# A change to a kernel

A Trainium2 kernel in Tile for eight cores. Each change is traced through the code before it is run; then its result is given, and at the end why.

## The kernel

This version passes the check below.

~~~python
from concourse import mybir
F32 = mybir.dt.float32
BF = mybir.dt.bfloat16
F32R = mybir.dt.float32r
ET = mybir.EngineType
ALU = mybir.AluOpType
ACTF = mybir.ActivationFunctionType
AX = mybir.AxisListType
T = 74
TP = 80
NR = 8
D = 256
CAP = 185
CW = 186
ST = (93, 92)
S0 = (0, 93)
NEG = -1.0e30
EPS = 1e-5
def input_shard_spec():
    e = ("core_a", "core_b", "hbm")
    return {
        "x": (e, None, None, None),
        "L0_ffn_w12": (e, None, None),
        "L0_ffn_w3": (e, None, None),
    }
def kernel(tc, ins, outs):
    nc = tc.nc
    V, A, P, G, SP = nc.vector, nc.scalar, nc.tensor, nc.gpsimd, nc.sync
    out = outs[0][:, :, :]
    ins = {k: v[tuple(slice(None) for _ in v.shape)] for k, v in ins.items()}
    with tc.sbuf_pool(name="const", bufs=1) as cp, tc.psum_pool(name="ptr", bufs=2) as ptr, \
            tc.psum_pool(name="pf", bufs=5) as pf, \
            tc.psum_pool(name="pw", bufs=1) as pwm, \
            tc.manual_schedule(engines={ET.PE, ET.Activation, ET.DVE}):
        def sb(shape, dt, name):
            return cp.tile(shape, dt, name=name)
        def pst(cols):
            return ptr.tile([128, cols], F32, name="tr")
        def psf(cols):
            return pf.tile([128, cols], F32, name="f")
        def pairs(ap):
            return ap.bitcast(F32)
        def asel(t_ap, pattern, op, fill, base, cm):
            G.affine_select(out=t_ap, in_=t_ap, pattern=pattern, compare_op=op, fill=fill, base=base,
                            channel_multiplier=cm)
        x = ins["x"]
        wp = sb([128, 2, 768], BF, "wp")
        wpv = ins["L0_tok_W_proj"].rearrange("(o p) d -> p o d", p=128)
        xp = sb([72, 768], BF, "xp")
        def xload(eng, j):
            eng.dma_start(out=xp[12 * j:12 * j + 12, :].rearrange("p (a f) -> p a f", a=16),
                          in_=x[:, :, 16 * j:16 * j + 16, :].rearrange("b (i a) q c -> (b i) a (q c)", a=16))
        def wload(key, name, pat="(o p) d -> p o d"):
            t = sb([128, 2, D], BF, name)
            SP.dma_start(out=t[:], in_=ins[key].rearrange(pat, **({"j": 2} if "j" in pat else {"p": 128})))
            return t
        zer = sb([128, 512], BF, "zer")
        idf = sb([128, 128], F32, "idf")
        idb = sb([128, 128], BF, "idb")
        amat = sb([128, D], BF, "amat")
        st1 = sb([T, 9], F32, "st1")
        st2 = sb([T, 9], F32, "st2")
        pt = [sb([128, 2, 37], F32, "pt%d" % c) for c in range(3)]
        sel = sb([128, 2, 37], BF, "sel")
        mask = sb([T, 4, T], BF, "mask")
        maskT = sb([T, 4, T], BF, "maskT")
        qz = [sb([128, 2, T], F32R, "qz%d" % q) for q in range(2)]
        onf = sb([128, 128], F32, "onf")
        mzf = sb([128, 2, 130], F32, "mzf")
        mt = sb([128, 2, 64], BF, "mt")
        zt = sb([128, 2], BF, "zt")
        bom = sb([128, D + 16], BF, "bom")
        hbx = sb([T, 16], F32, "hbx")
        selb = sb([128, T], BF, "selb")
        vx = sb([T, 4, 66], F32R, "vx")
        tri = sb([128, 128], BF, "tri")
        trj = sb([128, 128], BF, "trj")
        iota = sb([128, CW], BF, "iota")
        rI = sb([128, 5, 129], BF, "rI")
        xf = sb([TP, D], BF, "xf")
        msk = sb([TP, 8], BF, "msk")
        wgt = sb([TP, 8], BF, "wgt")
        A.preload_act_table_set("natural_log_exp_and_others")
        V.memset(zer[:], 0.0)
        V.memset(idf[:], 0.0)
        V.memset(amat[:], 0.0)
        V.memset(sel[:], 0.0)
        V.memset(mask[:], 0.0)
        V.memset(maskT[:], 0.0)
        for c in range(3):
            V.memset(pt[c][:], 0.0)
        V.memset(bom[:], 0.0)
        V.memset(st1[:], 0.0)
        V.memset(st1[:, 8:9], D * EPS)
        V.memset(st2[:], 0.0)
        V.memset(st2[:, 8:9], D * EPS * EPS / (1.0 + EPS))
        V.memset(onf[:], 1.0 / D)
        V.memset(selb[:], 0.0)
        V.memset(selb[0:1, :], 1.0)
        V.memset(vx[:].bitcast(F32), 1.0)
        for q in range(2):
            V.memset(qz[q][:].bitcast(F32), 0.0)
        V.memset(mzf[:], 0.0)
        V.memset(tri[:], 1.0)
        V.memset(trj[:], 1.0)
        V.memset(xf[:], 0.0)
        V.memset(msk[:], 0.0)
        V.memset(wgt[:], 0.0)
        gbb = [sb([128, 2], BF, "gbb%d" % i) for i in range(3)]
        betab = sb([128, 4], BF, "betab")
        with tc.manual_schedule(engines={ET.Pool, ET.SP}):
            xload(G, 4)
            xload(G, 5)
            asel(idf[:], [[-1, 128]], ALU.not_equal, 1.0, 0, 1)
            asel(sel[0:37], [[0, 2], [-1, 37]], ALU.not_equal, 1.0, 0, 1)
            asel(mask[:], [[0, 4], [-1, T]], ALU.is_ge, NEG, 0, 1)
            asel(sel[0:38], [[0, 2], [-1, 37]], ALU.is_ge, 1.0, 37000, -1000)
            asel(maskT[:], [[0, 4], [1, T]], ALU.is_ge, NEG, 0, -1)
            for i, k in enumerate(("L0_ffn_ln_gamma", "L0_ffn_ln_beta", "L0_attn_bo")):
                G.dma_start(out=gbb[i][:], in_=ins[k].rearrange("(p j) -> p j", j=2))
                if i == 0:
                    asel(mask[:, :, 0:37], [[0, 4], [0, 37]], ALU.is_ge, NEG, 36, -1)
                    asel(maskT[:, :, 37:T], [[0, 4], [0, 37]], ALU.is_ge, NEG, -37, 1)
            G.dma_start(out=betab[:], in_=ins["L0_attn_betas"].rearrange("a h b c -> (a h b c)").partition_broadcast(128))
            SP.dma_start(out=wp[:], in_=wpv)
            for j in range(4):
                xload(SP, j)
            SP.dma_start(out=amat[1:37, :], in_=ins["L0_tok_pos_emb"])
            SP.dma_start(out=amat[0:1, :], in_=ins["cls_tok"].rearrange("a b d -> (a b) d"))
            SP.dma_start(out=amat[37:38, :], in_=ins["L0_tok_b_proj"].unsqueeze(0))
            wq = wload("L0_attn_Wq", "wq")
            wk = wload("L0_attn_Wk", "wk")
            rw = sb([NR, D], BF, "rw")
            SP.dma_start(out=rw[:], in_=ins["L0_ffn_router_w"])
            wv = wload("L0_attn_Wv", "wv")
            wo = wload("L0_attn_Wo", "wo", "(p j) d -> p j d")
            mem = ins["L0_attn_mem"].rearrange("(c q) d e -> q d c e", q=2)
            for q in range(2):
                SP.dma_start(out=mt[64 * q:64 * q + 64], in_=mem[q])
            SP.dma_start(out=zt[:], in_=ins["L0_attn_z"].rearrange("(c q) d o -> (q d) (c o)", q=2))
            SP.dma_start(out=bom[0:1, 0:D], in_=ins["L0_attn_bo"].unsqueeze(0))
            w12 = sb([128, 2, 8, D], BF, "w12")
            w12v = ins["L0_ffn_w12"].rearrange("e (u p o) d -> p (e u) o d", u=2, p=128)
            for u in range(2):
                SP.dma_start(out=w12[:, u], in_=w12v[:, u])
            w3 = sb([128, 2, 1024], BF, "w3")
            SP.dma_start(out=w3[:], in_=ins["L0_ffn_w3"].rearrange("e (o p) f -> p (e o) f", p=128))
            gcf = sb([128, 2, 2], F32, "gcf")
            asel(tri[:], [[1, 128]], ALU.is_gt, 0.0, 0, -1)
            asel(trj[:], [[1, 128]], ALU.is_ge, 0.0, 0, -1)
            G.iota(iota[:], [[1, CW]], base=0, channel_multiplier=0, allow_small_or_imprecise_dtypes=True)
            G.memset(iota[:, CAP:CW], -5.0)
            for i in range(2):
                G.tensor_copy(out=gcf[:, i, :], in_=gbb[i][:])
            G.tensor_copy(out=rI[:, :, 0:128], in_=idf[:].unsqueeze(1).to_broadcast([128, 5, 128]))
            for q in range(2):
                rows = slice(64 * q, 64 * q + 64)
                G.tensor_copy(out=mzf[rows, :, 64 * q:64 * q + 64], in_=mt[rows])
                G.tensor_copy(out=mzf[rows, :, 128 + q:129 + q], in_=zt[rows].unsqueeze(2))
        V.tensor_copy(out=idb[:], in_=idf[:])
        idr = sb([T, T], F32R, "idr")
        G.tensor_copy(out=idr[:], in_=idf[0:T, 0:T])
        ge = sb([128, 8], F32, "ge")
        wm = pwm.tile([128, 512], F32, name="wm")
        def warm(n, cols=256):
            for _ in range(n):
                P.matmul(wm[:, 0:cols], lhsT=zer[:, 0:128], rhs=zer[:, 0:cols], start=True, stop=True)
        wpt = [sb([128, D], F32, "wpt%d" % c) for c in range(3)]
        pse = [pst(512), pst(512), psf(512)]
        hp = psf(512)
        P.matmul(hp[0:T, 0:D + 16], lhsT=zer[:, 0:T], rhs=zer[:, 0:D + 16], start=True, stop=False)
        warm(2 * 6)
        for c in range(3):
            for o in range(2):
                P.transpose(out=pse[c][:, o * 128:(o + 1) * 128], in_=pairs(wp[:, o, :])[:, c * 128:(c + 1) * 128], identity=idf[:])
            (A.copy if c else V.tensor_copy)(out=wpt[c][:], in_=pse[c][:, 0:256])
        xps = [psf(512), psf(512), psf(512)]
        for c in range(3):
            P.transpose(out=xps[c][:, 0:72], in_=pairs(xp[:])[:, c * 128:(c + 1) * 128], identity=idf[0:72, 0:72])
        for c in range(3):
            V.tensor_copy(out=pt[c][:, :, 1:37].rearrange("p b (i j) -> p b i j", j=6),
                          in_=xps[c][:, 0:72].rearrange("p (j b i) -> p b i j", j=6, b=2))
        for c in range(3):
            lt = pt[c][:].rearrange("p b n -> p (b n)").bitcast(BF).rearrange("p (n j) -> p n j", j=2)
            rt = wpt[c][:].bitcast(BF).rearrange("p (n j) -> p n j", j=2)
            for j in range(2):
                P.matmul(hp[0:T, 0:D], lhsT=lt[:, :, j], rhs=rt[:, :, j], start=False, stop=False)
        P.matmul(hp[0:T, 0:D], lhsT=sel[:].rearrange("p b n -> p (b n)"), rhs=amat[:], start=False, stop=True)
        def wT(name, extra=0):
            t = sb([128, D + extra], F32, name)
            return t, t[:].bitcast(BF).rearrange("p (n j) -> p n j", j=2)
        wqt, wqb = wT("wqt")
        wkt, wkb = wT("wkt")
        wvt, wvb = wT("wvt", 16)
        def wtr(src):
            ps = pst(512)
            for o in range(2):
                P.transpose(out=ps[:, o * 128:(o + 1) * 128], in_=pairs(src[:, o, :]), identity=idf[:])
            return ps
        mv1 = sb([T, 2], F32, "mv1")
        lv1 = sb([T, 1], F32, "lv1")
        r1 = sb([T, 1], F32, "r1")
        sd1 = sb([T, 1], F32, "sd1")
        xn = sb([T, D], F32, "xn")
        dr = sb([T, T], F32, "dr")
        rwt = sb([128, 2, 8], BF, "rwt")
        rwg = sb([128, 2, 8], F32, "rwg")
        rwc = sb([128, 2, 8], F32, "rwc")
        V.bn_stats(out=st1[:, 0:6], in_=hp[0:T, 0:D])
        pq = wtr(wq)
        V.bn_aggr(out=mv1[:], in_=st1[:])
        V.tensor_scalar(out=xn[:], in0=hp[0:T, 0:D], scalar1=mv1[:, 0:1], scalar2=None, op0=ALU.subtract)
        pk = wtr(wk)
        prw = wm[:, 256:512]
        for j in range(2):
            P.matmul(prw[:, j * 8:j * 8 + 8], lhsT=rw[:, j::2], rhs=idb[0:8, 0:8], start=True, stop=True)
        A.activation(out=lv1[:], in_=mv1[:, 1:2], func=ACTF.Ln)
        A.activation(out=r1[:], in_=lv1[:], func=ACTF.Exp, scale=-0.5)
        A.copy(out=wqt[:], in_=pq[:, 0:D])
        A.copy(out=wkt[:], in_=pk[:, 0:D])
        V.tensor_copy(out=rwt[:], in_=prw[:, 0:16].rearrange("p (j n) -> p j n", j=2))
        V.tensor_scalar(out=dr[:], in0=idf[0:T, 0:T], scalar1=r1[:], scalar2=None, op0=ALU.mult)
        V.tensor_tensor(out=rwg[:], in0=rwt[:], in1=gbb[0][:].unsqueeze(2).to_broadcast([128, 2, 8]), op=ALU.mult)
        sc = psf(512)
        sT = psf(512)
        P.matmul(sc[0:T, 0:4 * T], lhsT=idb[0:T, 0:T], rhs=mask[:].rearrange("p h k -> p (h k)"), start=True, stop=False)
        P.matmul(sT[0:T, 0:4 * T], lhsT=idb[0:T, 0:T], rhs=maskT[:].rearrange("p h k -> p (h k)"), start=True, stop=False)
        pm = prw[:, 16:24]
        for j in range(2):
            P.matmul(sc[:, 300 + j * T:300 + (j + 1) * T], lhsT=xn[:, j::2], rhs=dr[:], start=False, stop=True, skip_group_check=True)
        xh = sb([128, 2, T], BF, "xh")
        xl = sb([128, 2, T], BF, "xl")
        xpsv = sc[:, 300:300 + 2 * T].rearrange("p (j n) -> p j n", j=2)
        A.copy(out=xh[:], in_=xpsv)
        V.tensor_tensor(out=xl[:], in0=xpsv, in1=xh[:], op=ALU.subtract)
        wox = sb([128, 2, D + 16], F32R, "wox")
        pv = wtr(wv)
        A.copy(out=wvt[:, 0:D], in_=pv[:, 0:D])
        pw = psf(512)
        pwv = pw[:].rearrange("p (c n j) -> p c n j", c=2, j=2)
        for c in range(2):
            for j in range(2):
                P.matmul(pwv[:, c, :, j], lhsT=wo[:, j, c * 128:(c + 1) * 128], rhs=idb[:], start=True, stop=True)
        A.copy(out=wox[:, :, 0:D], in_=pw[:].rearrange("p (c n) -> p c n", c=2))
        warm(0, 128)
        qp = psf(512)
        kp = pst(512)
        for i, xx in enumerate((xh, xl)):
            for w, dst in ((wqb, qp), (wkb, kp)):
                for c in range(2):
                    for j in range(2):
                        P.matmul(dst[:, c * T:(c + 1) * T], lhsT=w[:, c * 128:(c + 1) * 128, j], rhs=xx[:, j, :],
                                 start=(i == 0 and c == 0 and j == 0), stop=(i == 1 and c == 1 and j == 1))
        kT = sb([128, 2, T], F32R, "kT")
        eq = sb([128, 2, T], F32, "eq")
        qpv = qp[:, 0:2 * T].rearrange("p (c n) -> p c n", c=2)
        A.copy(out=qz[0][0:64], in_=qpv[0:64])
        A.copy(out=qz[1][64:128], in_=qpv[64:128])
        V.tensor_copy(out=kT[:], in_=kp[:, 0:2 * T].rearrange("p (c n) -> p c n", c=2))
        A.activation(out=eq[:], in_=qpv, func=ACTF.Exp)
        A.activation(out=ge[:, 0:4], in_=betab[:], func=ACTF.Exp, scale=-1.0)
        A.activation(out=ge[:, 4:8], in_=betab[:], func=ACTF.Exp, scale=1.0)
        A.activation(out=sd1[:], in_=lv1[:], func=ACTF.Exp, scale=0.5)
        for j in range(2):
            P.matmul(pm, lhsT=onf[:], rhs=rwg[:, j, :], start=(j == 0), stop=(j == 1))
        V.tensor_tensor(out=rwc[:], in0=rwg[:], in1=pm.unsqueeze(1).to_broadcast([128, 2, 8]), op=ALU.subtract)
        rhv = [wvb[:, D + 8 * t:D + 8 * t + 8, :].rearrange("p n j -> p j n") for t in range(2)]
        G.tensor_copy(out=rhv[0], in_=rwc[:])
        G.tensor_tensor(out=rhv[1], in0=rwc[:], in1=rhv[0], op=ALU.subtract)
        G.tensor_scalar(out=ge[:], in0=ge[:], scalar1=1.0, scalar2=1.0e30, op0=ALU.add, op1=ALU.min)
        G.tensor_copy(out=vx[:, :, 64:65], in_=ge[0:T, 4:8].unsqueeze(2))
        for h in range(4):
            P.matmul(sc[0:T, h * T:(h + 1) * T], lhsT=qz[h % 2][:, h // 2, :], rhs=kT[:, h // 2, :], start=False, stop=(h == 3))
        for h in range(4):
            P.matmul(sT[0:T, h * T:(h + 1) * T], lhsT=kT[:, h // 2, :], rhs=qz[h % 2][:, h // 2, :], start=False, stop=False)
        vp = psf(512)
        for n, (xx, j) in enumerate(((xh, 0), (xh, 1), (xl, 0), (xl, 1))):
            P.matmul(vp[0:T, 0:D], lhsT=xx[:, j, :], rhs=wvb[:, 0:D, j], start=(n == 0), stop=(n == 3))
        nm = sb([T, 4], BF, "nm")
        sq = sb([128, 2, T], F32, "sq")
        V.tensor_scalar(out=eq[:], in0=eq[:], scalar1=1.0, scalar2=None, op0=ALU.min)
        V.tensor_reduce(out=nm[:], in_=sc[0:T, 0:4 * T].rearrange("p (h k) -> p h k", h=4), axis=AX.X, op=ALU.max, negate=True)
        V.scalar_tensor_tensor(out=sq[:], in0=qpv, scalar=0.0, in1=eq[:], op0=ALU.max, op1=ALU.add)
        for h in range(4):
            P.matmul(sT[0:T, h * T:(h + 1) * T], lhsT=nm[:, h:h + 1].to_broadcast([T, T]), rhs=idb[0:T, 0:T], start=False, stop=(h == 3))
        pT = sb([T, 4, T], F32R, "pT")
        A.activation(out=pT[:], in_=sT[0:T, 0:4 * T].rearrange("p (h k) -> p h k", h=4), func=ACTF.Exp)
        V.tensor_copy(out=vx[:, :, 0:64], in_=vp[0:T, 0:D].rearrange("p (h e) -> p h e", h=4))
        pmt = prw[:, 64:96]
        for c in range(2):
            for j in range(2):
                P.matmul(pmt[:, c * 16:c * 16 + 16], lhsT=wo[:, j, c * 128:(c + 1) * 128], rhs=wvb[:, D:D + 16, j], start=(j == 0), stop=(j == 1))
        pc = prw[0:T, 32:40]
        for j in range(2):
            P.matmul(pc, lhsT=gbb[1][:, j:j + 1].to_broadcast([128, T]), rhs=rwt[:, j, :], start=(j == 0), stop=(j == 1))
        am = [psf(512), pst(512)]
        zv = sc[0:T, 448:452].rearrange("p (c q) -> p c q", c=2)
        for c in range(2):
            P.matmul(zv[:, c, :], lhsT=sq[:, c, :], rhs=mzf[:, c, 128:130], start=True, stop=True)
        P.matmul(am[0][0:T, 0:128], lhsT=sq[:, 0, :], rhs=mzf[:, 0, 0:128], start=True, stop=True)
        av = psf(512)
        avv = av[0:T, 0:264].rearrange("p (h e) -> p h e", h=4)
        for h in range(4):
            P.matmul(avv[:, h, :], lhsT=pT[:, h, :], rhs=vx[:, h, :], start=True, stop=True)
        P.matmul(am[1][0:T, 0:128], lhsT=sq[:, 1, :], rhs=mzf[:, 1, 0:128], start=True, stop=True)
        for n, (xx, j) in enumerate(((xh, 0), (xh, 1), (xl, 0), (xl, 1))):
            P.matmul(vp[0:T, D:D + 16], lhsT=xx[:, j, :], rhs=wvb[:, D:D + 16, j], start=(n == 0), stop=(n == 3))
        cbc = sb([T, 8], F32, "cbc")
        mts = sb([128, 2, 8], F32, "mts")
        den = sb([T, 2, 2], F32, "den")
        oa = [sb([T, 128], F32R, "oa%d" % c) for c in range(2)]
        V.tensor_reduce(out=mts[:], in_=pmt.rearrange("p (c t n) -> p c n t", c=2, t=2), axis=AX.X, op=ALU.add)
        V.scalar_tensor_tensor(out=den[:], in0=zv, scalar=1e-6, in1=ge[0:T, 0:4].rearrange("p (c q) -> p c q", c=2),
                               op0=ALU.add, op1=ALU.mult)
        V.tensor_copy(out=cbc[:], in_=pc)
        V.reciprocal(out=den[:], in_=den[:])
        for c in range(2):
            for q in range(2):
                A.activation(out=oa[c][:, 64 * q:64 * q + 64], in_=am[c][0:T, 64 * q:64 * q + 64], func=ACTF.Copy, scale=den[:, c, q:q + 1])
        G.tensor_copy(out=wox[:, :, D:D + 8], in_=mts[:])
        G.tensor_tensor(out=wox[:, :, D + 8:D + 16], in0=mts[:], in1=wox[:, :, D:D + 8].bitcast(F32), op=ALU.subtract)
        w12t = [[sb([128, 4, 128], F32, "w12t%d%d" % (u, g)) for g in range(2)] for u in range(2)]
        def f12(u, g):
            ps = pst(512)
            for o in range(4):
                P.transpose(out=ps[:, o * 128:(o + 1) * 128], in_=pairs(w12[:, u, 4 * g + o, :]), identity=idf[:])
            def ev(eng):
                eng(out=w12t[u][g][:].rearrange("p o n -> p (o n)"), in_=ps[:])
            return ev
        w12b = [[w12t[u][g][:].bitcast(BF).rearrange("p o (n j) -> p o n j", j=2) for g in range(2)] for u in range(2)]
        w3t = [sb([128, 2, D], F32, "w3t%d" % g) for g in range(2)]
        w3v = [pairs(w3[:, o, :]).rearrange("p (n q) -> p q n", q=4) for o in range(2)]
        def f3(g):
            ps = (pst if g else psf)(512)
            for c in range(2):
                for o in range(2):
                    P.transpose(out=ps[:, c * 256 + o * 128:c * 256 + (o + 1) * 128], in_=w3v[o][:, 2 * g + c, :], identity=idf[:])
            def ev(eng, cs=slice(0, 2)):
                eng(out=w3t[g][:, cs, :], in_=ps[:].rearrange("p (c n) -> p c n", c=2)[:, cs, :])
            return ev
        w3b = [w3t[g][:].bitcast(BF).rearrange("p c (n j) -> p c n j", j=2) for g in range(2)]
        rs = sb([T, 4], F32, "rs")
        oq = sb([T, 4, 64], F32R, "oq")
        V.reciprocal(out=rs[:], in_=avv[:, :, 64])
        V.tensor_tensor(out=oq[:], in0=avv[:, :, 0:64], in1=rs[:].unsqueeze(2).to_broadcast([T, 4, 64]), op=ALU.mult)
        V.tensor_scalar(out=hbx[:], in0=vp[0:T, D:D + 16], scalar1=sd1[:], scalar2=None, op0=ALU.mult)
        h2 = hp
        e0 = f12(0, 0)
        ot = psf(512)
        oT = sb([128, 2, T], F32R, "oT")
        oqf = oq[:].rearrange("p h e -> p (h e)")
        for n, (src, c) in enumerate(((oa[0][:], 0), (oqf[:, 0:128], 0), (oqf[:, 128:256], 1), (oa[1][:], 1))):
            P.matmul(ot[:, c * T:(c + 1) * T], lhsT=src, rhs=idr[:], start=(n == 0), stop=(n == 3))
        A.copy(out=oT[:], in_=ot[:, 0:2 * T].rearrange("p (c n) -> p c n", c=2))
        for j in range(2):
            P.matmul(h2[0:T, D:D + 16], lhsT=gbb[2][:, j:j + 1].to_broadcast([128, T]), rhs=wvb[:, D:D + 16, j], start=False, stop=True, skip_group_check=True)
        P.matmul(h2[0:T, 0:D + 16], lhsT=selb[:], rhs=bom[:], start=False, stop=True, skip_group_check=True)
        P.matmul(h2[0:T, D:D + 16], lhsT=idf[0:T, 0:T], rhs=hbx[:], start=False, stop=True, skip_group_check=True)
        e0(A.copy)
        for c in range(2):
            P.matmul(h2[0:T, 0:D + 16], lhsT=oT[:, c, :], rhs=wox[:, c, :], start=False, stop=True, skip_group_check=True)
        e1 = f12(1, 0)
        e2 = f12(0, 1)
        mv2 = sb([T, 2], F32, "mv2")
        lv2 = sb([T, 1], F32, "lv2")
        r2 = sb([T, 1], F32, "r2")
        nmr = sb([T, 1], F32, "nmr")
        lr = sb([T, 8], F32, "lr")
        lg = sb([T, 8], F32, "lg")
        m8 = sb([T, 8], F32, "m8")
        V.bn_stats(out=st2[:, 0:6], in_=h2[0:T, 0:D])
        V.bn_aggr(out=mv2[:], in_=st2[:])
        A.activation(out=lv2[:], in_=mv2[:, 1:2], func=ACTF.Ln, scale=1.0 + EPS)
        A.activation(out=r2[:], in_=lv2[:], func=ACTF.Exp, scale=-0.5)
        e2(A.copy)
        V.tensor_reduce(out=lr[:], in_=h2[0:T, D:D + 16].rearrange("p (t n) -> p n t", t=2), axis=AX.X, op=ALU.add)
        e1(V.tensor_copy)
        V.scalar_tensor_tensor(out=lg[:], in0=lr[:], scalar=r2[:], in1=cbc[:, 0:8], op0=ALU.mult, op1=ALU.add)
        V.tensor_scalar(out=nmr[:], in0=mv2[:, 0:1], scalar1=r2[:], scalar2=-1.0, op0=ALU.mult, op1=ALU.mult)
        V.tensor_scalar(out=lg[:], in0=lg[:], scalar1=1.0e4, scalar2=-1.0e4, op0=ALU.min, op1=ALU.max)
        A.activation(out=xf[0:T, :], in_=h2[0:T, 0:D], func=ACTF.Identity, scale=r2[:], bias=nmr[:])
        V.max(out=m8[:], in_=lg[:])
        V.tensor_scalar(out=msk[0:T, :], in0=lg[:], scalar1=m8[:, 1:2], scalar2=None, op0=ALU.is_ge)
        dl = sb([T, 8], F32, "dl")
        ex = sb([T, 8], F32, "ex")
        me = sb([T, 8], F32, "me")
        ssum = sb([T, 1], F32, "ssum")
        V.tensor_scalar(out=dl[:], in0=lg[:], scalar1=m8[:, 0:1], scalar2=None, op0=ALU.subtract)
        A.activation(out=ex[:], in_=dl[:], func=ACTF.Exp)
        A.preload_act_table(ACTF.Silu)
        V.scalar_tensor_tensor(out=me[:], in0=lg[:], scalar=m8[:, 1:2], in1=ex[:], op0=ALU.is_ge, op1=ALU.mult, accum_out=ssum[:])
        V.tensor_scalar(out=ssum[:], in0=ssum[:], scalar1=1e-12, scalar2=None, op0=ALU.add)
        xall = sb([128, 5, D], BF, "xall")
        rall = sb([128, 5], BF, "rall")
        wall = sb([128, 5], BF, "wall")
        con = [sb([128, NR, T], BF, "con%d" % h) for h in range(2)]
        rcv = [sb([128, NR, T], BF, "rcv%d" % h) for h in range(2)]
        fin = [sb([T, 128], BF, "fin%d" % h) for h in range(2)]
        fall = sb([T, NR, D], BF, "fall")
        with tc.collective(replica_groups=[list(range(8))],
                           shared_outs=[xall[:], rall[:], wall[:], rcv[0][:], rcv[1][:], fall[:]], sems=7) as cc:
            s0, s1, s2, s3, s4, s5, s6 = cc.sems
            cc.remote_dma_broadcast_einops(rall[:], msk[:], remote_sem=s1, rearrange="R (p c) S -> S (R p) c", sizes={"c": 5})
            cc.remote_dma_broadcast_einops(xall[:], xf[:], remote_sem=s0, repeat="R (p c) f -> S (R p) c f", sizes={"c": 5})
            V.reciprocal(out=ssum[:], in_=ssum[:])
            V.tensor_scalar(out=wgt[0:T, :], in0=me[:], scalar1=ssum[:], scalar2=None, op0=ALU.mult)
            cc.remote_dma_broadcast_einops(wall[:], wgt[:], remote_sem=s5, rearrange="R (p c) S -> S (R p) c", sizes={"c": 5})
            e3 = f12(1, 1)
            e5 = f3(1)
            warm(2, 256)
            e3(A.copy)
            e5(A.copy)
            cc.wait_inc(s1, 16, acquire=[rall[:]])
            pp = psf(512)
            for c in range(4, -1, -1):
                P.matmul(pp[:, 0:c + 1], lhsT=tri[:], rhs=rall[:, c:c + 1].to_broadcast([128, c + 1]), start=(c == 4), stop=False)
                if c < 4:
                    P.matmul(pp[:, c + 1:5], lhsT=trj[:], rhs=rall[:, c:c + 1].to_broadcast([128, 4 - c]), start=False, stop=(c == 0))
            posm = sb([128, 5], F32, "posm")
            S = [sb([128, CW], BF, "S%d" % r) for r in range(5)]
            V.scalar_tensor_tensor(out=posm[:], in0=rall[:], scalar=-1000.0, in1=pp[:, 0:5], op0=ALU.mult, op1=ALU.add)
            xg = [psf(512), psf(512)]
            e4 = f3(0)
            warm(0, 128)
            for r in range(5):
                V.tensor_scalar(out=S[r][:], in0=iota[:], scalar1=posm[:, r:r + 1], scalar2=1000.0, op0=ALU.subtract, op1=ALU.is_equal)
                if r == 0:
                    cc.wait_inc(s0, 16, acquire=[xall[:]])
                    cc.wait_inc(s5, 16, acquire=[wall[:]])
                for j in range(2):
                    P.matmul(xg[j][:, 0:CW], lhsT=xall[:, r, j::2], rhs=S[r][:], start=(r == 0), stop=(r == 4))
            G.tensor_copy(out=rI[:, :, 128:129], in_=wall[:].unsqueeze(2))
            xgs = sb([128, 2, CW], BF, "xgs")
            V.tensor_scalar(out=xgs[:, 0, :], in0=xg[0][:, 0:CW], scalar1=gcf[:, 0, 0:1], scalar2=gcf[:, 1, 0:1], op0=ALU.mult, op1=ALU.add)
            A.activation(out=xgs[:, 1, :], in_=xg[1][:, 0:CW], func=ACTF.Identity, scale=gcf[:, 0, 1:2], bias=gcf[:, 1, 1:2])
            hT = [sb([128, 2, CW], BF, "hT%d" % c) for c in range(4)]
            sg = [sb([128, 2, CW], F32, "sg%d" % c) for c in range(4)]
            PT = [sb([ST[s], NR, TP], BF, "PT%d" % s) for s in range(2)]
            def gu(c):
                gp, up = psf(512), (psf, pst, pst, psf)[c](512)
                for dst, u in ((gp, 0), (up, 1)):
                    for k in range(2):
                        for j in range(2):
                            o = 2 * c + k
                            P.matmul(dst[:, k * CW:(k + 1) * CW], lhsT=w12b[u][o // 4][:, o % 4, :, j], rhs=xgs[:, j, :], start=(j == 0), stop=(j == 1))
                A.activation(out=sg[c][:].rearrange("p k n -> p (k n)"), in_=gp[:, 0:2 * CW], func=ACTF.Silu)
                V.tensor_tensor(out=hT[c][:].rearrange("p k n -> p (k n)"), in0=up[:, 0:2 * CW],
                                in1=sg[c][:].rearrange("p k n -> p (k n)"), op=ALU.mult)
            wp8 = [sb([ST[s], 5], F32, "wp8%d" % s) for s in range(2)]
            ws = [sb([ST[s], 1], F32, "ws%d" % s) for s in range(2)]
            def ptt(s, g):
                pb = wm if s and g else (psf if s else pst)(512)
                c0, m = 3 * g, 3 - g
                pv = pb[0:ST[s], 0:129 * m].rearrange("p (c n) -> p c n", c=m)
                for c in range(m):
                    P.matmul(pv[:, c, :], lhsT=S[c0 + c][:, S0[s]:S0[s] + ST[s]], rhs=rI[:, c0 + c, :], start=True, stop=True)
                cpy = A.copy if s else V.tensor_copy
                cpy(out=PT[s][:].rearrange("p r (n c) -> p c r n", c=5)[:, c0:c0 + m],
                    in_=pv[:, :, 0:128].rearrange("p c (r n) -> p c r n", r=NR))
                cpy(out=wp8[s][:, c0:c0 + m].unsqueeze(2), in_=pv[:, :, 128:129])
            for s in range(2):
                for g in range(2):
                    ptt(s, g)
            gu(0)
            e4(A.copy, slice(0, 1))
            gu(1)
            e4(A.copy, slice(1, 2))
            gu(2)
            gu(3)
            h2s = sb([T, D], F32, "h2s")
            A.copy(out=h2s[:], in_=h2[0:T, 0:D])
            for s in range(2):
                V.tensor_reduce(out=ws[s][:], in_=wp8[s][:], axis=AX.X, op=ALU.add)
            ysb = [[sb([ST[s], 128], BF, "ysb%d%d" % (h, s)) for s in range(2)] for h in range(2)]
            yp = [[psf(512), psf(512)] for h in range(2)]
            ny = [[0, 0], [0, 0]]
            def ymm(h, s, c):
                for k in range(2):
                    P.matmul(yp[h][s][0:ST[s], 0:128], lhsT=hT[c][:, k, S0[s]:S0[s] + ST[s]], rhs=w3b[c // 2][:, c % 2, h * 128:h * 128 + 128, k],
                             start=(ny[h][s] == 0), stop=(ny[h][s] == 7))
                    ny[h][s] += 1
            for c in range(3):
                for s in range(2):
                    ymm(0, s, c)
            ymm(1, 0, 0)
            ymm(1, 1, 0)
            ymm(0, 0, 3)
            ymm(0, 1, 3)
            for c in range(1, 4):
                for s in range(2):
                    ymm(1, s, c)
            for h in range(2):
                for s in range(2):
                    if s:
                        A.activation(out=ysb[h][s][:], in_=yp[h][s][0:ST[s], 0:128], func=ACTF.Copy, scale=ws[s][:])
                    else:
                        V.tensor_scalar(out=ysb[h][s][:], in0=yp[h][s][0:ST[s], 0:128], scalar1=ws[s][:], scalar2=None, op0=ALU.mult)
            for h in range(2):
                ops = [pst(512), pst(512)] if h else [psf(512), wm]
                for g in range(2):
                    for s in range(2):
                        P.matmul(ops[g][:, 0:4 * T], lhsT=ysb[h][s][:], rhs=PT[s][:, 4 * g:4 * g + 4, 0:T], start=(s == 0), stop=(s == 1))
                    (A.copy if g else V.tensor_copy)(out=con[h][:, 4 * g:4 * g + 4, :].rearrange("p r n -> p (r n)"), in_=ops[g][:, 0:4 * T])
            for h in range(2):
                cc.remote_dma_broadcast_einops(rcv[h][:], con[h][:], remote_sem=(s2, s3)[h], rearrange="R p S n -> S p R n")
            warm(4, 256)
            for h in range(2):
                fp = psf(512)
                cc.wait_inc((s2, s3)[h], 16, acquire=[rcv[h][:]])
                for r in range(NR):
                    P.matmul(fp[0:T, 0:128], lhsT=rcv[h][:, r, :], rhs=idb[:], start=(r == 0), stop=(r == NR - 1))
                V.tensor_tensor(out=fin[h][:], in0=fp[0:T, 0:128], in1=h2s[:, h * 128:(h + 1) * 128], op=ALU.add)
                cc.remote_dma_broadcast_einops(fall[:, :, h * 128:(h + 1) * 128], fin[h][:], remote_sem=(s4, s6)[h], repeat="R p f -> S p R f")
            cc.wait_inc(s4, 16, acquire=[fall[:]])
            cc.wait_inc(s6, 16, acquire=[fall[:]])
        SP.dma_start(out=out.rearrange("b t d -> (b t) d").rearrange("(r p) d -> p r d", p=T), in_=fall[:])
~~~

## The check

Each version is built for the chip and then run in the instruction-level simulator with its race detector on. The run must end, and the outputs must be finite and agree with the reference within bounds. A version can fail by a data race, a semaphore race, a deadlock, NaN or inf, wrong values, a read of memory that it has not written, or a refusal by the build. The simulator fills memory that was never written with NaN and refuses most reads of bytes that still belong to an earlier tile. Tile gives a tile its slot at its first write; tiles of one tag take their slots in the order in which the code first writes them, while other ready work may be reordered; a deadlock over slots is found when the kernel is built.

## Change 1, to the kernel above

~~~diff
--- before.py
+++ after.py
@@ -64,7 +64,6 @@
         sel = sb([128, 2, 37], BF, "sel")
         mask = sb([T, 4, T], BF, "mask")
         maskT = sb([T, 4, T], BF, "maskT")
-        qz = [sb([128, 2, T], F32R, "qz%d" % q) for q in range(2)]
         onf = sb([128, 128], F32, "onf")
         mzf = sb([128, 2, 130], F32, "mzf")
         mt = sb([128, 2, 64], BF, "mt")
@@ -98,8 +97,6 @@
         V.memset(selb[:], 0.0)
         V.memset(selb[0:1, :], 1.0)
         V.memset(vx[:].bitcast(F32), 1.0)
-        for q in range(2):
-            V.memset(qz[q][:].bitcast(F32), 0.0)
         V.memset(mzf[:], 0.0)
         V.memset(tri[:], 1.0)
         V.memset(trj[:], 1.0)
@@ -121,7 +118,6 @@
                 if i == 0:
                     asel(mask[:, :, 0:37], [[0, 4], [0, 37]], ALU.is_ge, NEG, 36, -1)
                     asel(maskT[:, :, 37:T], [[0, 4], [0, 37]], ALU.is_ge, NEG, -37, 1)
-            G.dma_start(out=betab[:], in_=ins["L0_attn_betas"].rearrange("a h b c -> (a h b c)").partition_broadcast(128))
             SP.dma_start(out=wp[:], in_=wpv)
             for j in range(4):
                 xload(SP, j)
@@ -139,6 +135,7 @@
                 SP.dma_start(out=mt[64 * q:64 * q + 64], in_=mem[q])
             SP.dma_start(out=zt[:], in_=ins["L0_attn_z"].rearrange("(c q) d o -> (q d) (c o)", q=2))
             SP.dma_start(out=bom[0:1, 0:D], in_=ins["L0_attn_bo"].unsqueeze(0))
+            SP.dma_start(out=betab[:], in_=ins["L0_attn_betas"].rearrange("a h b c -> (a h b c)").partition_broadcast(128))
             w12 = sb([128, 2, 8, D], BF, "w12")
             w12v = ins["L0_ffn_w12"].rearrange("e (u p o) d -> p (e u) o d", u=2, p=128)
             for u in range(2):
@@ -169,7 +166,7 @@
         pse = [pst(512), pst(512), psf(512)]
         hp = psf(512)
         P.matmul(hp[0:T, 0:D + 16], lhsT=zer[:, 0:T], rhs=zer[:, 0:D + 16], start=True, stop=False)
-        warm(2 * 6)
+        warm(2 * 5)
         for c in range(3):
             for o in range(2):
                 P.transpose(out=pse[c][:, o * 128:(o + 1) * 128], in_=pairs(wp[:, o, :])[:, c * 128:(c + 1) * 128], identity=idf[:])
@@ -254,9 +251,9 @@
         kT = sb([128, 2, T], F32R, "kT")
         eq = sb([128, 2, T], F32, "eq")
         qpv = qp[:, 0:2 * T].rearrange("p (c n) -> p c n", c=2)
-        A.copy(out=qz[0][0:64], in_=qpv[0:64])
-        A.copy(out=qz[1][64:128], in_=qpv[64:128])
-        V.tensor_copy(out=kT[:], in_=kp[:, 0:2 * T].rearrange("p (c n) -> p c n", c=2))
+        qT = sb([128, 2, T], F32R, "qT")
+        V.tensor_copy(out=qT[:], in_=qpv)
+        A.copy(out=kT[:], in_=kp[:, 0:2 * T].rearrange("p (c n) -> p c n", c=2))
         A.activation(out=eq[:], in_=qpv, func=ACTF.Exp)
         A.activation(out=ge[:, 0:4], in_=betab[:], func=ACTF.Exp, scale=-1.0)
         A.activation(out=ge[:, 4:8], in_=betab[:], func=ACTF.Exp, scale=1.0)
@@ -270,9 +267,9 @@
         G.tensor_scalar(out=ge[:], in0=ge[:], scalar1=1.0, scalar2=1.0e30, op0=ALU.add, op1=ALU.min)
         G.tensor_copy(out=vx[:, :, 64:65], in_=ge[0:T, 4:8].unsqueeze(2))
         for h in range(4):
-            P.matmul(sc[0:T, h * T:(h + 1) * T], lhsT=qz[h % 2][:, h // 2, :], rhs=kT[:, h // 2, :], start=False, stop=(h == 3))
+            P.matmul(sc[0:T, h * T:(h + 1) * T], lhsT=qT[64 * (h % 2):64 * (h % 2) + 64, h // 2, :], rhs=kT[64 * (h % 2):64 * (h % 2) + 64, h // 2, :], start=False, stop=(h == 3))
         for h in range(4):
-            P.matmul(sT[0:T, h * T:(h + 1) * T], lhsT=kT[:, h // 2, :], rhs=qz[h % 2][:, h // 2, :], start=False, stop=False)
+            P.matmul(sT[0:T, h * T:(h + 1) * T], lhsT=kT[64 * (h % 2):64 * (h % 2) + 64, h // 2, :], rhs=qT[64 * (h % 2):64 * (h % 2) + 64, h // 2, :], start=False, stop=False)
         vp = psf(512)
         for n, (xx, j) in enumerate(((xh, 0), (xh, 1), (xl, 0), (xl, 1))):
             P.matmul(vp[0:T, 0:D], lhsT=xx[:, j, :], rhs=wvb[:, 0:D, j], start=(n == 0), stop=(n == 3))
@@ -286,13 +283,6 @@
         pT = sb([T, 4, T], F32R, "pT")
         A.activation(out=pT[:], in_=sT[0:T, 0:4 * T].rearrange("p (h k) -> p h k", h=4), func=ACTF.Exp)
         V.tensor_copy(out=vx[:, :, 0:64], in_=vp[0:T, 0:D].rearrange("p (h e) -> p h e", h=4))
-        pmt = prw[:, 64:96]
-        for c in range(2):
-            for j in range(2):
-                P.matmul(pmt[:, c * 16:c * 16 + 16], lhsT=wo[:, j, c * 128:(c + 1) * 128], rhs=wvb[:, D:D + 16, j], start=(j == 0), stop=(j == 1))
-        pc = prw[0:T, 32:40]
-        for j in range(2):
-            P.matmul(pc, lhsT=gbb[1][:, j:j + 1].to_broadcast([128, T]), rhs=rwt[:, j, :], start=(j == 0), stop=(j == 1))
         am = [psf(512), pst(512)]
         zv = sc[0:T, 448:452].rearrange("p (c q) -> p c q", c=2)
         for c in range(2):
@@ -303,22 +293,25 @@
         for h in range(4):
             P.matmul(avv[:, h, :], lhsT=pT[:, h, :], rhs=vx[:, h, :], start=True, stop=True)
         P.matmul(am[1][0:T, 0:128], lhsT=sq[:, 1, :], rhs=mzf[:, 1, 0:128], start=True, stop=True)
+        pmt = prw[:, 64:96]
+        for c in range(2):
+            for j in range(2):
+                P.matmul(pmt[:, c * 16:c * 16 + 16], lhsT=wo[:, j, c * 128:(c + 1) * 128], rhs=wvb[:, D:D + 16, j], start=(j == 0), stop=(j == 1))
+        pc = prw[0:T, 32:40]
+        for j in range(2):
+            P.matmul(pc, lhsT=gbb[1][:, j:j + 1].to_broadcast([128, T]), rhs=rwt[:, j, :], start=(j == 0), stop=(j == 1))
         for n, (xx, j) in enumerate(((xh, 0), (xh, 1), (xl, 0), (xl, 1))):
             P.matmul(vp[0:T, D:D + 16], lhsT=xx[:, j, :], rhs=wvb[:, D:D + 16, j], start=(n == 0), stop=(n == 3))
         cbc = sb([T, 8], F32, "cbc")
         mts = sb([128, 2, 8], F32, "mts")
         den = sb([T, 2, 2], F32, "den")
         oa = [sb([T, 128], F32R, "oa%d" % c) for c in range(2)]
-        V.tensor_reduce(out=mts[:], in_=pmt.rearrange("p (c t n) -> p c n t", c=2, t=2), axis=AX.X, op=ALU.add)
         V.scalar_tensor_tensor(out=den[:], in0=zv, scalar=1e-6, in1=ge[0:T, 0:4].rearrange("p (c q) -> p c q", c=2),
                                op0=ALU.add, op1=ALU.mult)
-        V.tensor_copy(out=cbc[:], in_=pc)
         V.reciprocal(out=den[:], in_=den[:])
         for c in range(2):
             for q in range(2):
                 A.activation(out=oa[c][:, 64 * q:64 * q + 64], in_=am[c][0:T, 64 * q:64 * q + 64], func=ACTF.Copy, scale=den[:, c, q:q + 1])
-        G.tensor_copy(out=wox[:, :, D:D + 8], in_=mts[:])
-        G.tensor_tensor(out=wox[:, :, D + 8:D + 16], in0=mts[:], in1=wox[:, :, D:D + 8].bitcast(F32), op=ALU.subtract)
         w12t = [[sb([128, 4, 128], F32, "w12t%d%d" % (u, g)) for g in range(2)] for u in range(2)]
         def f12(u, g):
             ps = pst(512)
@@ -343,7 +336,11 @@
         oq = sb([T, 4, 64], F32R, "oq")
         V.reciprocal(out=rs[:], in_=avv[:, :, 64])
         V.tensor_tensor(out=oq[:], in0=avv[:, :, 0:64], in1=rs[:].unsqueeze(2).to_broadcast([T, 4, 64]), op=ALU.mult)
+        V.tensor_reduce(out=mts[:], in_=pmt.rearrange("p (c t n) -> p c n t", c=2, t=2), axis=AX.X, op=ALU.add)
+        V.tensor_copy(out=cbc[:], in_=pc)
         V.tensor_scalar(out=hbx[:], in0=vp[0:T, D:D + 16], scalar1=sd1[:], scalar2=None, op0=ALU.mult)
+        G.tensor_copy(out=wox[:, :, D:D + 8], in_=mts[:])
+        G.tensor_tensor(out=wox[:, :, D + 8:D + 16], in0=mts[:], in1=wox[:, :, D:D + 8].bitcast(F32), op=ALU.subtract)
         h2 = hp
         e0 = f12(0, 0)
         ot = psf(512)
~~~

### Trace

1. Hunks in order.
 - `qz` (two [128, 2, T] F32R tiles in `const`) is no longer declared.
 - The two `qz` memsets on VectorE go.
 - The `betab` load leaves the GpSimd queue.
 - The `betab` load is put on the SP queue after `bom` and before `w12`.
 - `warm(2 * 6)` becomes `warm(2 * 5)`: ten matmuls into `wm` instead of twelve.
 - One new tile `qT` [128, 2, T] F32R is filled by `V.tensor_copy`; `kT` is now filled by `A.copy`.
 - The eight score matmuls into `sc` and `sT` contract over 64 partitions, 0:64 or 64:128, instead of 128.
 - The `pmt` and `pc` matmuls (bank `wm`, columns 320:352 and 288:296) move behind `am[1]`.
 - The `mts` and `cbc` reads and the two GpSimd writes of `wox[:, :, D:D + 16]` move behind `oq`.

2. `qT` bytes. Does anything read an unwritten part? `V.tensor_copy(out=qT[:], in_=qpv)` writes all 128 partitions, 2 x 74 columns, before the first score matmul. `kT` is likewise written whole by `A.copy(out=kT[:], ...)`. No `qz` use remains in the printed text: both score loops name `qT`. The zero half of `qz` is not needed, because the 64-partition slices drop the other head on both operands.

3. Head arithmetic. h=0: partitions 0:64, chunk 0. h=1: 64:128, chunk 0. h=2: 0:64, chunk 1. h=3: 64:128, chunk 1. Previously `qz[1]` held zeros in 0:64, so h=1 summed only over 64:128. The sum is the same, so values are right if every write lands.

4. Operand legality. Both operands of each matmul start at partition 0 or 64, matching each other; the output starts at partition 0. The Trainium skill's TensorE page gives start partitions 0/32/64/96 as the row positions, so the form is legal. F32R into F32 PSUM is unchanged.

5. The target bank of these matmuls. `sc = psf(512)` is 512 fp32, a whole 2 KiB bank. The four outputs are `sc[0:T, h * T:(h + 1) * T]`: columns 0:74, 74:148, 148:222, 222:296, all on partitions 0..73, hence quadrants 0, 1 and 2 of the same bank. What orders h=0 against h=1? Both are on TensorE with no other instruction between them in the loop. Before the change each occupied all 128 rows of the array, so no two used disjoint row tiles. Now h=0 sits on rows 0-63 and h=1 on rows 64-127.

6. Does queue order close that? The Trainium skill's PSUM page says that different row tiles may not access one PSUM bank at the same time and that software must synchronise them; it measured a collision error from two row tiles of one tiling mode at four or more fp32 columns. Here there are 74. The TensorE page adds that matmuls in different row groups run concurrently, with starts about 4 ns apart. Start and end order is kept, but the writes overlap in time. Tile adds no wait between two TensorE instructions in one tensor: only queue order, which is not enough across row tiles. No line places a wait between h=0 and h=1, and `manual_schedule` for PE only fixes the order as written.

7. Further trips. h=1 to h=2 goes from rows 64-127 back to 0-63, again in `sc`; h=2 to h=3 likewise. The `sT` loop repeats the pattern: outputs `sT[0:T, h * T:(h + 1) * T]`, bank `sT`, the same alternating slices. That is three adjacent pairs in each bank, six in all. From the last `sc` matmul to the first of `sT` the bank changes, so that pair does not collide.

8. Did the kernel already do this elsewhere? `rw[:, j::2]` has 8 partitions, `xp` transposes have 72, `idb[0:T, 0:T]` has 74, and the others 128. All begin at partition 0, so any two share row group 0. There is no pair on disjoint rows in the printed text; the new loops are the first.

9. Accumulation bits. The mask matmuls `start=True` clear the bits of the whole bank on the quadrants they touch and set them over 4*T columns; the scores use `start=False` and add. Apart from the overlap, this holds.

10. `betab` on SP. It is BF to BF, so no cast, and a plain copy that broadcasts the source. Its readers are the two `ge` activations, which wait through Tile's dependency. The tile is still declared before use.

11. `pmt`/`pc`. Could something overwrite `prw` first? `pm` in columns 272:280 is read by `rwc`, earlier in V's order. `warm(0, 128)` issues nothing. The next `wm` writers are `warm(2, 256)`, columns 0:256, and `ptt`, both after `mts` and `cbc`. `cbc` is read only by `lg`, later.

12. `wox` extras. They are written by GpSimd after `mts`; the reader is `rhs=wox[:, c, :]` in the `h2` loop, later in program order, so Tile makes it wait. V's order `oq`, `mts`, `cbc`, `hbx` needs only earlier work: no cycle.

13. Slots. The order of `psf` and `pst` first writes is unchanged, and `vp`'s last reader `hbx` still precedes `ot`. SBUF shrinks by one such tile, so space is no question.

14. Weighing. The moved reads, the DMA and the slots close. What stays open is steps 5 to 7: adjacent writes from row tiles 0-63 and 64-127 into one bank and the same quadrants with nothing to separate them, on every schedule. The forecast is an unordered PSUM bank access, first between h=0 and h=1 in `sc`. The remaining doubt is whether the check models concurrent row tiles.

Verdict before the run: it fails with a data race (chance of passing: 23 in 100).

### Result

The version failed with a data race.

~~~text
concourse.bass_interp.WorkerRaceCondition: Worker process crashed during simulation: 1 (exit code 1), 2 (exit code 1), 3 (exit code 1), 4 (exit code 1), 5 (exit code 1), 6 (exit code 1), 7 (exit code 1), 8 (exit code 1)
Worker 1 raised bass_rust.PsumBankConflict: PSUM bank conflict (core 0): PE WRITE(f_313) and the earlier PE WRITE(f_313) both use PSUM bank 6, partitions 0-31, and nothing orders them: the earlier instruction is PE instruction #104 and engine PE is only synchronized with PE instructions through #101. PSUM collision: two Tensor Engine matmuls from different row tiles (stationary operands at SBUF partitions 0 and 64, tiling mode 64x128) write the same PSUM bank quadrant (partitions 0-73 and 0-73) without ordering. The PE array runs different row tiles of one tiling mode concurrently; on trn2 thi [cut]
Prior Instruction I-368 :  PE Matmult wait:S[Activation_88]>=10 out=[dt.float32@f_313_set:[[512, 74], [1, 74]]] in=[dt.float32r@kT_352_set:[[148, 64], [1, 74]], dt.float32r@qT_354_set:[[148, 64], [1, 74]]] start_tensor_calc=False stop_tensor_calc=False tile_size=(64, 128) tile_position=(0, 0)  layer=timed_kernel
Current Instruction I-369 :  PE Matmult out=[dt.float32@f_313_set+74:[[512, 74], [1, 74]]] in=[dt.float32r@kT_352_set+9472:[[148, 64], [1, 74]], dt.float32r@qT_354_set+9472:[[148, 64], [1, 74]]] start_tensor_calc=False stop_tensor_calc=False tile_size=(64, 128) tile_position=(64, 0)  layer=timed_kernel
Prior Instruction Traceback:
File "kernel.py", line 270, in kernel
P.matmul(sc[0:T, h * T:(h + 1) * T], lhsT=qT[64 * (h % 2):64 * (h % 2) + 64, h // 2, :], rhs=kT[64 * (h % 2):64 * (h % 2) + 64, h // 2, :], start=False, stop=(h == 3))
~~~

## Trying a fix

Steps 5 to 7 found it: instructions I-368 and I-369, PE writes at `tile_position` (0, 0) and (64, 0), are the h=0 and h=1 matmuls into `f_313`, bank 6; PE is synchronized only through #101, not #104. The message is cut. Full-row operands cure both the `sc` and `sT` loops, within the existing eight banks.

~~~diff
--- before.py
+++ after.py
@@ -65,4 +65,5 @@
         mask = sb([T, 4, T], BF, "mask")
         maskT = sb([T, 4, T], BF, "maskT")
+        qT = sb([128, 2, 2, T], F32R, "qT")
         onf = sb([128, 128], F32, "onf")
         mzf = sb([128, 2, 130], F32, "mzf")
@@ -98,4 +99,5 @@
         V.memset(selb[0:1, :], 1.0)
         V.memset(vx[:].bitcast(F32), 1.0)
+        V.memset(qT[:].bitcast(F32), 0.0)
         V.memset(mzf[:], 0.0)
         V.memset(tri[:], 1.0)
@@ -252,6 +254,6 @@
         eq = sb([128, 2, T], F32, "eq")
         qpv = qp[:, 0:2 * T].rearrange("p (c n) -> p c n", c=2)
-        qT = sb([128, 2, T], F32R, "qT")
-        V.tensor_copy(out=qT[:], in_=qpv)
+        for q in range(2):
+            V.tensor_copy(out=qT[64 * q:64 * q + 64, :, q, :], in_=qpv[64 * q:64 * q + 64])
         A.copy(out=kT[:], in_=kp[:, 0:2 * T].rearrange("p (c n) -> p c n", c=2))
         A.activation(out=eq[:], in_=qpv, func=ACTF.Exp)
@@ -268,7 +270,7 @@
         G.tensor_copy(out=vx[:, :, 64:65], in_=ge[0:T, 4:8].unsqueeze(2))
         for h in range(4):
-            P.matmul(sc[0:T, h * T:(h + 1) * T], lhsT=qT[64 * (h % 2):64 * (h % 2) + 64, h // 2, :], rhs=kT[64 * (h % 2):64 * (h % 2) + 64, h // 2, :], start=False, stop=(h == 3))
+            P.matmul(sc[0:T, h * T:(h + 1) * T], lhsT=qT[:, h // 2, h % 2, :], rhs=kT[:, h // 2, :], start=False, stop=(h == 3))
         for h in range(4):
-            P.matmul(sT[0:T, h * T:(h + 1) * T], lhsT=kT[64 * (h % 2):64 * (h % 2) + 64, h // 2, :], rhs=qT[64 * (h % 2):64 * (h % 2) + 64, h // 2, :], start=False, stop=False)
+            P.matmul(sT[0:T, h * T:(h + 1) * T], lhsT=kT[:, h // 2, :], rhs=qT[:, h // 2, h % 2, :], start=False, stop=False)
         vp = psf(512)
         for n, (xx, j) in enumerate(((xh, 0), (xh, 1), (xl, 0), (xl, 1))):
~~~

All eight score matmuls contract over 128 partitions, so no two lie on different row tiles and queue order suffices. The single `qT` tile is zeroed once; its two copies fill only each head's own half, so the other head contributes zero. It takes 1184 bytes per partition, the total of the two former `qz` tiles. PSUM slots are unchanged. The remaining risk is a second fault in the moved `betab` load or the moved reads, which steps 10 to 13 close. Chance of passing: 92 in 100.

The patched version passed the check.

The pass confirms the pairing: with eight full-row score matmuls no race is reported; the patched version was not run on a chip. The patch cures the fault and needs no wait between the score matmuls. It gives up the 64-partition contraction, the dropped zero fill and the tile space saved. The single `qT`, the `kT` copy on ScalarE, `warm(2 * 5)` and the moved lines stay. No other printed place needs mending.

## Why change 1 failed

The rule comes from the Trainium skill's PSUM page and from the message: matmuls on different row tiles may not access one PSUM bank at the same time, and TensorE queue order does not separate them. Before the change, the zeros in `qz` let every score matmul span all 128 rows, so the score loops held no such pair. A chip would be harmed too: that page measured error 1004 at four or more fp32 columns, and these writes have 74.

The trace in hindsight. The forecast was right. Steps 5 and 6 decided it, and both hold.

Step 8 is false in "and the others 128": the `ysb` operands contract over 93 and 92 partitions, and `xn`, `pT`, `oa` and `hbx` over 74. Its conclusion stands, since all of them start at partition 0.

Step 10's "It is BF to BF, so no cast" rests on an input dtype that is not printed. The patched version keeps that load on SP and passes, which settles it for the check. It also keeps the moved `pmt`, `pc`, `mts` and `wox` lines of steps 11 and 12. The doubt whether the check models concurrent row tiles is closed.

To carry over. When matmuls contract over partition slices that lie on different row tiles, such as 0:64 and 64:128, check whether two of them that no wait separates write the same PSUM bank and quadrant. TensorE queue order does not separate them; operands that share a row tile, different banks or a wait between them do.
